# A change to a kernel

A Trainium2 kernel in raw Bass. Each change is traced through the code before it is run; then its result is given, and at the end why.

## The inputs

From the reference program:

~~~python
kernel_name = 'mk_conv_preact_d1_conv_nchw768_r2_e411df'
_drawn_inputs = setup_inputs
def setup_inputs(seed: int=0):
    np.random.seed(seed)
    _w = jnp.asarray
    def _rec_inputs():
        import jax
        import jax.numpy as jnp
        _gk = jax.random.key(seed)
        x = -0.0002221 + 1 * jax.random.normal(jax.random.fold_in(_gk, 1), (32, 384, 32, 32), jnp.float32)
        return x
    x = _rec_inputs()
    def _L0_conv_setup():
        import jax, jax.numpy as jnp
        import numpy as np
        DIM = 384
        HEADS = 12
        B, C, H, W = (32, DIM, 32, 32)
        key = jax.random.key(seed)
        k1, k2, k3, k4 = jax.random.split(key, 4)
        x = jax.random.normal(k1, (B, C, H, W), dtype=jnp.float32)
        scale = 1.0 / np.sqrt(DIM)
        qkv_w = jax.random.normal(k2, (DIM, DIM), dtype=jnp.float32) * scale
        temp = jnp.ones((HEADS, 1), dtype=jnp.float32)
        out_w = jax.random.normal(k3, (DIM, DIM), dtype=jnp.float32) * scale
        out_b = jax.random.normal(k4, (DIM,), dtype=jnp.float32) * 0.01
        return {'x': x, 'qkv_w': qkv_w, 'temp': temp, 'out_w': out_w, 'out_b': out_b}
    _L0_conv_all = _L0_conv_setup()
    _L0_conv_in = {k: v for k, v in _L0_conv_all.items() if k in ('qkv_w', 'temp', 'out_w', 'out_b')}
    del _L0_conv_all
    return {'x': x, 'L0_conv_qkv_w': _L0_conv_in['qkv_w'], 'L0_conv_temp': _L0_conv_in['temp'], 'L0_conv_out_w': _L0_conv_in['out_w'], 'L0_conv_out_b': _L0_conv_in['out_b']}
def setup_inputs(seed=0):
    import zlib
    import numpy as np
    out = dict(_drawn_inputs(seed))
    spreads = {'L0_conv_temp': (1.0, 0.6)}
    factors = {'L0_conv_out_b': 6.263}
    for name, (base, spread) in spreads.items():
        noise = np.random.default_rng([zlib.crc32(name.encode()), seed]).standard_normal(out[name].shape)
        drawn = base * np.exp(spread * noise) if base else spread * noise
        out[name] = jnp.asarray(drawn.astype(out[name].dtype))
    for name, factor in factors.items():
        out[name] = (out[name] * factor).astype(out[name].dtype)
    return out
~~~

## The kernel

This version passes the check below.

~~~python
from contextlib import ExitStack
import concourse.bass as bass
from concourse import mybir
ALU = mybir.AluOpType
ACT = mybir.ActivationFunctionType
F32 = mybir.dt.float32
F32R = mybir.dt.float32r
I32 = mybir.dt.int32
AX_X = mybir.AxisListType.X
P = 128
GROUPS = 32
GN_EPS = 1e-5
NORM_FLOOR = 1e-12
SUM_FLOOR = 1e-8
SLOTS = 4
BANK = 512
QUAD = 32
RSQRT_SEED = 0x5F3759DF
NEWTON = 3
GN_MEASURED, GN_AGGREGATED, GN_VARIANCES, GN_STEPS = 1, 2, 8, 13 + 3 * NEWTON
HEADSUM_STEPS = 4
SM_SHIFTED, SM_PI, SM_PI_SUM, SM_STEPS = 3, 6, 7, 11
U_STEPS = 4
class Image:
    def __init__(self, number, slot):
        self.number, self.slot = number, slot % SLOTS
    def __add__(self, n):
        return Image(self.number + n, self.slot + n)
    def __sub__(self, n):
        return self + -n
    def follows(self, n):
        return not isinstance(self.number, int) or self.number >= n
    def counts(self, each, more=0):
        return self.number * each + more
    def of(self, dram):
        known = isinstance(self.number, int)
        return dram[self.number] if known else dram[bass.ds(self.number, 1)].squeeze(0)
FIRST = Image(0, 0)
def conv_attention(nc, x, qkv_w, temp, out_w, out_b, y):
    B, C, H, W = x.shape
    N = H * W
    HEADS = temp.shape[0]
    D = C // HEADS
    T = C // P
    HPT = P // D
    HALVES = N // BANK
    BLOCKS = N // P
    QUADS = P // QUAD
    PER_GROUP = C // GROUPS // T
    assert D == QUAD and T * P == C and HALVES * BANK == N and PER_GROUP * GROUPS == P
    x_img = x.rearrange("b (p t) h w -> b p (t h w)", t=T)
    y_img = y.rearrange("b (p t) h w -> b p (t h w)", t=T)
    with ExitStack() as ctx:
        def sb(name, shape, dt=F32):
            return ctx.enter_context(nc.sbuf_tensor(name, shape, dt))
        def pb(name, shape):
            return ctx.enter_context(nc.psum_tensor(name, shape, F32))
        def sem(name):
            return ctx.enter_context(nc.semaphore(name))
        X = sb("X", [P, SLOTS, T * N])
        XN = sb("XN", [P, T, N])
        XH = sb("XH", [P, T, N], F32R)
        XL = sb("XL", [P, T, N], F32R)
        WV = sb("WV", [P, 2, T, N])
        WS = sb("WS", [P, 2, T, N])
        UH = sb("UH", [P, T, N], F32R)
        UL = sb("UL", [P, T, N], F32R)
        W1H = sb("W1H", [P, T, C], F32R)
        W1L = sb("W1L", [P, T, C], F32R)
        W2H = sb("W2H", [P, T, C], F32R)
        W2L = sb("W2L", [P, T, C], F32R)
        identity = sb("identity", [P, P])
        head_mask = sb("head_mask", [P, T, QUAD])
        ones = sb("ones", [P, P])
        temp_row = sb("temp_row", [1, HEADS])
        temp_o = sb("temp_o", [P, T])
        bias = sb("bias", [P, T])
        stats = sb("stats", [P, T * HALVES, 6])
        wait_cell = sb("wait_cell", [P, 1])
        part_mv = sb("part_mv", [P, 2, QUAD])
        turned_mv = sb("turned_mv", [P, 2, QUAD])
        gsum = sb("gsum", [P, QUAD // PER_GROUP])
        dmean = sb("dmean", [P, QUAD])
        dmean2 = sb("dmean2", [P, QUAD])
        spread = sb("spread", [P, QUAD])
        gvarsum = sb("gvarsum", [P, QUAD // PER_GROUP])
        gvar = sb("gvar", [P, QUAD // PER_GROUP])
        seed = sb("seed", [P, QUAD // PER_GROUP])
        root = sb("root", [P, QUAD // PER_GROUP])
        root_t = sb("root_t", [P, 2, QUAD // PER_GROUP])
        turned_norm = sb("turned_norm", [P, 2, QUAD])
        norm = sb("norm", [P, 2, 2, QUAD])
        sumsq = sb("sumsq", [P, T])
        inv = sb("inv", [P, 3, T])
        headsum = sb("headsum", [P, T, QUAD])
        ST = sb("ST", [P, BLOCKS, QUAD])
        smax = sb("smax", [P, BLOCKS])
        SE = sb("SE", [P, BLOCKS, HEADS])
        EX = sb("EX", [P, BLOCKS, HEADS])
        ssum = sb("ssum", [P, BLOCKS])
        srec = sb("srec", [P, BLOCKS])
        PI = sb("PI", [P, HEADS, BLOCKS])
        pi_sum = sb("pi_sum", [P, HEADS])
        PIT = sb("PIT", [HEADS * BLOCKS, P])
        PIB = sb("PIB", [P, T, N])
        pick = sb("pick", [P, T, HEADS])
        pi_tot = sb("pi_tot", [P, 3, T])
        dots = sb("dots", [P, 3, T])
        pi_dram = nc.dram_tensor("pi", [HEADS, N], F32).ap()
        acc = pb("acc", [P, T, N])
        scores = pb("scores", [P, BANK])
        turned_pi = scores[0:HEADS * BLOCKS, N // QUADS:N // QUADS + P]
        small = pb("small", [P, BANK])
        tot_ps = small[:, 0:HEADS]
        temp_ps = scores[:, 0:HEADS]
        first_loaded = [sem(f"first_loaded_{t}") for t in range(T)]
        x_loaded = sem("x_loaded")
        y_stored = sem("y_stored")
        w1_loaded = sem("w1_loaded")
        w2_loaded = sem("w2_loaded")
        consts_loaded = sem("consts_loaded")
        masks_step = sem("masks_step")
        ones_set = sem("ones_set")
        temp_spread = sem("temp_spread")
        temp_kept = sem("temp_kept")
        weights_turned = sem("weights_turned")
        weights_hi = sem("weights_hi")
        weights_lo = sem("weights_lo")
        gn_step = sem("gn_step")
        xn_done = sem("xn_done")
        xh_done = sem("xh_done")
        xl_done = sem("xl_done")
        m1_done = sem("m1_done")
        squared = sem("squared")
        w_kept = sem("w_kept")
        headsum_step = sem("headsum_step")
        scores_done = sem("scores_done")
        sm_step = sem("sm_step")
        exp_done = sem("exp_done")
        pi_turned = sem("pi_turned")
        pi_kept = sem("pi_kept")
        pi_written = sem("pi_written")
        tot_done = sem("tot_done")
        pi_spread = [sem(f"pi_spread_{t}") for t in range(T)]
        u_step = sem("u_step")
        uh_done = sem("uh_done")
        ul_done = sem("ul_done")
        m2_done = sem("m2_done")
        y_done = sem("y_done")
        def turned(k):
            return acc[:, k // 2, (k % 2) * BANK:(k % 2) * BANK + C]
        raw_w1 = WV[:, 0].rearrange("p t n -> p (t n)")[:, 0:T * C].rearrange("p (t c) -> p t c", t=T)
        raw_w2 = WS[:, 0].rearrange("p t n -> p (t n)")[:, 0:T * C]
        def has(j):
            return not isinstance(j.number, int) or 0 <= j.number < B
        def norm_of(j):
            return norm[:, j.slot % 2, 0, 0:1], norm[:, j.slot % 2, 1, 0:1]
        def w_tile(j, t):
            return WV[:, j.slot % 2, t, :]
        def square_tile(j, t):
            return WS[:, j.slot % 2, t, :]
        def x_tile(j, t):
            return X[:, j.slot, t * N:(t + 1) * N]
        def pipeline(eng, step, first, last):
            loop_first, loop_end = 2, B - 2
            assert (loop_end - loop_first) % SLOTS == 0
            for i in range(first, loop_first):
                step(Image(i, i))
            with eng.Fori(loop_first, loop_end - SLOTS + 1, SLOTS) as i:
                for k in range(SLOTS):
                    step(Image(i + k, loop_first + k))
            for i in range(loop_end, last + 1):
                step(Image(i, i))
        block = ctx.enter_context(nc.Block())
        @block.sync
        def _(sp):
            def load(j):
                if has(j):
                    if j.follows(2):
                        sp.wait_ge(x_loaded, j.counts(16, -16))
                    sp.dma_start(X[:, j.slot, :], j.of(x_img)).then_inc(x_loaded, 16)
            for t in range(T):
                sp.dma_start(x_tile(FIRST, t), FIRST.of(x_img)[:, t * N:(t + 1) * N]).then_inc(first_loaded[t], 16)
            sp.dma_start(raw_w1, qkv_w.rearrange("(t p) c -> p t c", t=T)).then_inc(w1_loaded, 16)
            sp.dma_start(raw_w2, out_w.rearrange("(p t) o -> p (t o)", t=T)).then_inc(w2_loaded, 16)
            for j in range(1, SLOTS):
                load(Image(j, j))
            def store(j, t):
                if has(j):
                    sp.wait_ge(y_done, j.counts(T, t + 1))
                    sp.dma_start(j.of(y_img)[:, t * N:(t + 1) * N], x_tile(j, t)).then_inc(y_stored, 16)
            def spread_pi(j):
                if has(j):
                    sp.wait_ge(pi_kept, j.counts(1, 1))
                    sp.dma_start(pi_dram.rearrange("h (b n) -> (h b) n", n=P), PIT[:]).then_inc(pi_written, 16)
                    sp.wait_ge(pi_written, j.counts(16, 16))
                    for t in range(T):
                        sp.dma_start(PIB[:, t, :], pi_dram[t * HPT:(t + 1) * HPT].unsqueeze(1).to_broadcast([HPT, D, N]))\
                            .then_inc(pi_spread[t], 16)
            def step(i):
                store(i - 2, 2)
                if has(i - 2) and has(i + 2):
                    sp.wait_ge(y_stored, (i - 2).counts(T * 16, T * 16))
                    load(i + 2)
                spread_pi(i)
                store(i - 1, 0)
                store(i - 1, 1)
            pipeline(sp, step, 0, B + 1)
            sp.wait_ge(y_stored, B * T * 16)
        @block.gpsimd
        def _(pool):
            pool.memset(identity[:], 0.0).then_inc(masks_step, 1)
            pool.memset(head_mask[:], 1.0).then_inc(masks_step, 1)
            pool.wait_ge(masks_step, 2)
            pool.affine_select(out=identity[:], in_=identity[:], compare_op=ALU.not_equal, fill=1.0, base=0,
                               pattern=[[-1, P]], channel_multiplier=1).then_inc(masks_step, 1)
            pool.affine_select(out=head_mask[:], in_=head_mask[:], compare_op=ALU.is_ge, fill=0.0, base=0,
                               pattern=[[P, T], [-D, QUAD]], channel_multiplier=1).then_inc(masks_step, 1)
            pool.wait_ge(masks_step, 4)
            pool.affine_select(out=head_mask[:], in_=head_mask[:], compare_op=ALU.is_ge, fill=0.0, base=D - 1,
                               pattern=[[-P, T], [D, QUAD]], channel_multiplier=-1).then_inc(masks_step, 1)
            def u_lo(j, t):
                if has(j):
                    pool.wait_ge(uh_done, j.counts(T, t + 1))
                    if j.follows(1):
                        pool.wait_ge(m2_done, j.counts(T))
                    pool.tensor_tensor(UL[:, t, :], w_tile(j, t), UH[:, t, :].bitcast(F32),
                                       ALU.subtract).then_inc(ul_done, 1)
            def x_lo(j, t):
                if has(j) and j.follows(1):
                    pool.wait_ge(xn_done, j.counts(T, t + 1))
                    pool.wait_ge(xh_done, j.counts(T, t + 1))
                    pool.wait_ge(m1_done, j.counts(T))
                    pool.tensor_tensor(XL[:, t, :], XN[:, t, :], XH[:, t, :].bitcast(F32),
                                       ALU.subtract).then_inc(xl_done, 1)
            def step(i):
                for t in range(T):
                    u_lo(i - 1, t)
                for t in range(T):
                    x_lo(i + 1, t)
            pipeline(pool, step, 0, B)
        @block.scalar
        def _(act):
            act.dma_start(temp_row[:], temp.rearrange("h a -> a h")).then_inc(consts_loaded, 16)
            act.dma_start(bias[:], out_b.rearrange("(p t) -> p t", t=T)).then_inc(consts_loaded, 16)
            for k in range(2 * T):
                act.wait_ge(weights_turned, k + 1)
                act.activation(W1H[:, k, :] if k < T else W2H[:, k - T, :], turned(k), ACT.Copy,
                               scale=1.0 if k < T else -1.0).then_inc(weights_hi, 1)
            def step(i):
                def u_hi(t):
                    j = i - 1
                    if has(j):
                        act.wait_ge(u_step, U_STEPS * j.counts(T, t + 1))
                        if j.follows(1):
                            act.wait_ge(m2_done, j.counts(T))
                        if j.follows(1):
                            act.wait_ge(ul_done, j.counts(T, t + 1 - T))
                        act.activation(UH[:, t, :], w_tile(j, t), ACT.Copy).then_inc(uh_done, 1)
                def square_w(t):
                    if has(i):
                        act.wait_ge(m1_done, i.counts(T, t + 1))
                        if i.follows(2):
                            act.wait_ge(u_step, U_STEPS * i.counts(T, t + 1 - 2 * T))
                            act.wait_ge(scores_done, i.counts(1, -1))
                        if i.follows(1):
                            act.wait_ge(headsum_step, i.counts(HEADSUM_STEPS))
                        act.activation(square_tile(i, t), acc[:, t, :], ACT.Square,
                                       accum_out=sumsq[:, t:t + 1]).then_inc(squared, 1)
                def keep_w(t):
                    if has(i):
                        act.wait_ge(m1_done, i.counts(T, t + 1))
                        if i.follows(2):
                            act.wait_ge(uh_done, i.counts(T, t + 1 - 2 * T))
                            act.wait_ge(ul_done, i.counts(T, t + 1 - 2 * T))
                        act.activation(w_tile(i, t), acc[:, t, :], ACT.Copy).then_inc(w_kept, 1)
                def normalise(t):
                    j = i + 1
                    if has(j) and j.follows(1):
                        rstd_j, shift_j = norm_of(j)
                        act.wait_ge(gn_step, j.counts(GN_STEPS, GN_STEPS))
                        act.wait_ge(xl_done, j.counts(T, t + 1 - T))
                        act.activation(XN[:, t, :], x_tile(j, t), ACT.Identity, bias=shift_j,
                                       scale=rstd_j).then_inc(xn_done, 1)
                def x_hi(t):
                    j = i + 1
                    if has(j):
                        rstd_j, shift_j = norm_of(j)
                        act.wait_ge(gn_step, j.counts(GN_STEPS, GN_STEPS))
                        if j.follows(1):
                            act.wait_ge(m1_done, j.counts(T))
                            act.wait_ge(xl_done, j.counts(T, t + 1 - T))
                        act.activation(XH[:, t, :], x_tile(j, t), ACT.Identity, bias=shift_j,
                                       scale=rstd_j).then_inc(xh_done, 1)
                def exponentials():
                    if has(i):
                        act.wait_ge(sm_step, i.counts(SM_STEPS, SM_SHIFTED))
                        act.activation(EX[:], SE[:], ACT.Exp).then_inc(exp_done, 1)
                def keep_pi():
                    if has(i):
                        act.wait_ge(pi_turned, i.counts(1, 1))
                        if i.follows(1):
                            act.wait_ge(pi_written, i.counts(16))
                        act.activation(PIT[:], turned_pi, ACT.Copy).then_inc(pi_kept, 1)
                square_w(0)
                keep_w(0)
                u_hi(0)
                square_w(1)
                u_hi(1)
                keep_w(1)
                u_hi(2)
                square_w(2)
                keep_w(2)
                normalise(0)
                x_hi(0)
                exponentials()
                normalise(1)
                keep_pi()
                x_hi(1)
                normalise(2)
                x_hi(2)
            pipeline(act, step, -1, B)
        @block.tensor
        def _(pe):
            def turn_weights(ks):
                columns1 = raw_w1.rearrange("p o (c k) -> p k o c", k=T)
                columns2 = raw_w2.rearrange("p (m o c) -> p o m c", m=T, o=T)
                for k in ks:
                    for m in range(T):
                        raw = columns1[:, k, m, :] if k < T else columns2[:, k - T, m, :]
                        last = pe.transpose(turned(k)[:, m * P:(m + 1) * P], raw, identity[:])
                    last.then_inc(weights_turned, 1)
            def term(out, m, left, right, n, k):
                w, r = left[n == 1], right[n == 2]
                for h in range(HALVES):
                    last = pe.matmul(out[:, h * BANK:(h + 1) * BANK], w[:, k, m * P:(m + 1) * P],
                                     r[:, k, h * BANK:(h + 1) * BANK], start=(n == 0 and k == 0),
                                     stop=(n == 2 and k == T - 1))
                return last
            def product(out, m, left, right, before, inside):
                order = [(n, k) for k in range(T) for n in (0, 1)] + [(2, k) for k in range(T)]
                for n, k in order:
                    before(n, k)
                    if (n, k) in inside:
                        inside[n, k]()
                    last = term(out, m, left, right, n, k)
                return last
            def first_product(i, t):
                def before(n, k):
                    if t == 0 and n == 0:
                        pe.wait_ge(xh_done, i.counts(T, k + 1))
                    if t == 0 and n == 2:
                        pe.wait_ge(xl_done, i.counts(T, k + 1))
                if has(i):
                    if i.follows(2):
                        pe.wait_ge(y_done, i.counts(T, t + 1 - 2 * T))
                    elif i.follows(1):
                        pe.wait_ge(squared, i.counts(T, t + 1 - T))
                        pe.wait_ge(w_kept, i.counts(T, t + 1 - T))
                    product(acc[:, t, :], t, (W1H, W1L), (XH, XL), before, {}).then_inc(m1_done, 1)
            def second_product(j, t, inside):
                def before(n, k):
                    if t == 0 and n == 0:
                        pe.wait_ge(uh_done, j.counts(T, k + 1))
                    if t == 0 and n == 2:
                        pe.wait_ge(ul_done, j.counts(T, k + 1))
                if not has(j):
                    for other in inside.values():
                        other()
                    return
                pe.wait_ge(squared, (j + 1).counts(T, t + 1))
                pe.wait_ge(w_kept, (j + 1).counts(T, t + 1))
                product(acc[:, t, :], t, (W2H, W2L), (UH, UL), before, inside).then_inc(m2_done, 1)
            def last_product(j):
                for k in range(T):
                    last_k = k == T - 1
                    for n, t in [(n, t) for n in (0, 1) for t in range(T)] + [(2, t) for t in range(T)]:
                        if n == 0 and t == 0:
                            pe.wait_ge(uh_done, j.counts(T, k + 1))
                        if n == 2 and t == 0:
                            pe.wait_ge(ul_done, j.counts(T, k + 1))
                        if n == 0 and k == 0:
                            pe.wait_ge(y_done, j.counts(T, t + 1 - T))
                        last = term(acc[:, t, :], t, (W2H, W2L), (UH, UL), n, k)
                        if n == 2 and last_k:
                            last.then_inc(m2_done, 1)
            def head_sums(i):
                if not has(i):
                    return
                pe.wait_ge(headsum_step, i.counts(HEADSUM_STEPS, HEADSUM_STEPS))
                pe.wait_ge(squared, i.counts(T, T))
                if i.follows(1):
                    pe.wait_ge(sm_step, i.counts(SM_STEPS, 1 - SM_STEPS))
                if i.follows(1):
                    pe.wait_ge(pi_kept, i.counts(1))
                for t in range(T):
                    for q in range(QUADS):
                        block_q = square_tile(i, t).rearrange("p (b q r) -> p q b r", q=QUADS, r=QUAD)[:, q]
                        last = pe.matmul(scores[q * QUAD:(q + 1) * QUAD, 0:N // QUADS], headsum[:, t, :],
                                         block_q, start=(t == 0), stop=(t == T - 1))
                last.then_inc(scores_done, 1)
            def pi_sums(i):
                if has(i):
                    pe.wait_ge(sm_step, i.counts(SM_STEPS, SM_PI_SUM))
                    pe.matmul(tot_ps, ones[:], pi_sum[:], start=True, stop=True).then_inc(tot_done, 1)
            def turn_pi(i):
                if has(i):
                    pe.wait_ge(sm_step, i.counts(SM_STEPS, SM_PI))
                    pe.transpose(turned_pi, PI[:].rearrange("p h b -> p (h b)"), identity[:]).then_inc(pi_turned, 1)
            def step(i):
                if not has(i) and has(i - 1):
                    last_product(i - 1)
                    return
                for t in range(T):
                    first_product(i, t)
                second_product(i - 1, 0, {(2, 0): lambda: head_sums(i)})
                second_product(i - 1, 1, {(1, 1): lambda: turn_pi(i), (2, 0): lambda: pi_sums(i)})
                second_product(i - 1, 2, {})
            pe.wait_ge(masks_step, 5)
            pe.wait_ge(w1_loaded, 16)
            turn_weights(range(T))
            pe.wait_ge(w2_loaded, 16)
            turn_weights(range(T, 2 * T))
            pe.wait_ge(consts_loaded, 32)
            pe.wait_ge(ones_set, 1)
            pe.matmul(temp_ps, ones[0:1, :], temp_row[0:1, :], start=True, stop=True).then_inc(temp_spread, 1)
            pe.wait_ge(weights_lo, 2 * T)
            pipeline(pe, step, 0, B)
        @block.vector
        def _(dve):
            def at_channels(out, per_head):
                return dve.tensor_tensor(out, head_mask[:, :, 0:HEADS],
                                         per_head.unsqueeze(1).to_broadcast([P, T, HEADS]), ALU.mult)
            dve.memset(ones[:], 1.0).then_inc(ones_set, 1)
            dve.memset(part_mv[:], 0.0).then_inc(ones_set, 1)
            def weights_lower():
                for k in range(2 * T):
                    dve.wait_ge(weights_hi, k + 1)
                    hi, lo = (W1H[:, k, :], W1L[:, k, :]) if k < T else (W2H[:, k - T, :], W2L[:, k - T, :])
                    dve.scalar_tensor_tensor(lo, turned(k), 1.0 if k < T else -1.0, hi.bitcast(F32), ALU.mult,
                                             ALU.subtract).then_inc(weights_lo, 1)
                dve.wait_ge(temp_spread, 1)
                at_channels(pick[:], temp_ps).then_inc(temp_kept, 1)
                dve.wait_ge(temp_kept, 1)
                dve.tensor_reduce(temp_o[:], pick[:], AX_X, ALU.add).then_inc(temp_kept, 1)
            def chain(semaphore, base):
                done = [0]
                def link(instruction, follows=True):
                    done[0] += 1
                    instruction.then_inc(semaphore, 1)
                    if follows:
                        dve.wait_ge(semaphore, base + done[0])
                return link
            def group_stats(j, tiles):
                if not has(j):
                    return
                if j.follows(1):
                    dve.wait_ge(x_loaded, j.counts(16))
                for t in tiles:
                    if not j.follows(1):
                        dve.wait_ge(first_loaded[t], 16)
                    for h in range(HALVES):
                        last = dve.bn_stats(stats[:, t * HALVES + h, :], x_tile(j, t)[:, h * BANK:(h + 1) * BANK])
                    if t == T - 1:
                        last.then_inc(gn_step, 1)
            def group_moments(j):
                if not has(j):
                    return
                dve.wait_ge(gn_step, j.counts(GN_STEPS, GN_MEASURED))
                dve.memset(wait_cell[:], 0.0)
                dve.bn_aggr(part_mv[:, :, 0], stats[:].rearrange("p k s -> p (k s)")).then_inc(gn_step, 1)
            def over_groups(row):
                return row.rearrange("p (g k) -> p g k", k=PER_GROUP)
            def to_partitions(row):
                return row.unsqueeze(2).to_broadcast([P, QUAD // PER_GROUP, PER_GROUP])
            def group_variances(j):
                if not has(j):
                    return
                link = chain(gn_step, j.counts(GN_STEPS, GN_AGGREGATED))
                dve.wait_ge(gn_step, j.counts(GN_STEPS, GN_AGGREGATED))
                link(dve.transpose(turned_mv[:].rearrange("p k q -> p (k q)"), part_mv[:].rearrange("p k q -> p (k q)")))
                link(dve.tensor_reduce(gsum[:], over_groups(turned_mv[:, 0, :]), AX_X, ALU.add))
                link(dve.scalar_tensor_tensor(over_groups(dmean[:]), to_partitions(gsum[:]), 1.0 / PER_GROUP,
                                              over_groups(turned_mv[:, 0, :]), ALU.mult, ALU.subtract))
                link(dve.tensor_tensor(dmean2[:], dmean[:], dmean[:], ALU.mult))
                link(dve.tensor_tensor(spread[:], dmean2[:], turned_mv[:, 1, :], ALU.add))
                link(dve.tensor_reduce(gvarsum[:], over_groups(spread[:]), AX_X, ALU.add), follows=False)
            def group_norm(j):
                if not has(j):
                    return
                link = chain(gn_step, j.counts(GN_STEPS, GN_VARIANCES))
                dve.wait_ge(gn_step, j.counts(GN_STEPS, GN_VARIANCES))
                link(dve.tensor_scalar(gvar[:], gvarsum[:], 1.0 / PER_GROUP, GN_EPS, ALU.mult, ALU.add))
                link(dve.tensor_scalar(seed[:].bitcast(I32), gvar[:].bitcast(I32), 1, None, ALU.logical_shift_right))
                link(dve.tensor_scalar(root[:].bitcast(I32), seed[:].bitcast(I32), -1.0, float(RSQRT_SEED),
                                       ALU.mult, ALU.add))
                for n in range(NEWTON):
                    link(dve.scalar_tensor_tensor(root_t[:, 0, :], root[:], -0.5, root[:], ALU.mult, ALU.mult))
                    link(dve.tensor_tensor(root_t[:, 1, :], root_t[:, 0, :], gvar[:], ALU.mult))
                    if n < NEWTON - 1:
                        link(dve.scalar_tensor_tensor(root[:], root_t[:, 1, :], 1.5, root[:], ALU.add, ALU.mult))
                link(dve.scalar_tensor_tensor(over_groups(turned_norm[:, 0, :]), to_partitions(root_t[:, 1, :]), 1.5,
                                              to_partitions(root[:]), ALU.add, ALU.mult))
                link(dve.scalar_tensor_tensor(over_groups(turned_norm[:, 1, :]), to_partitions(gsum[:]),
                                              -1.0 / PER_GROUP, over_groups(turned_norm[:, 0, :]), ALU.mult, ALU.mult))
                if j.follows(2):
                    dve.wait_ge(xn_done, j.counts(T, -T))
                    dve.wait_ge(xh_done, j.counts(T, -T))
                link(dve.transpose(norm[:, j.slot % 2].rearrange("p k q -> p (k q)"),
                                   turned_norm[:].rearrange("p k q -> p (k q)")), follows=False)
            def normalise_first():
                rstd_j, shift_j = norm_of(FIRST)
                dve.wait_ge(gn_step, GN_STEPS)
                for t in range(T):
                    dve.tensor_scalar(XN[:, t, :], x_tile(FIRST, t), rstd_j, shift_j, ALU.mult, ALU.add)\
                        .then_inc(xn_done, 1)
                    dve.wait_ge(xn_done, t + 1)
                    dve.wait_ge(xh_done, t + 1)
                    dve.tensor_tensor(XL[:, t, :], XN[:, t, :], XH[:, t, :].bitcast(F32), ALU.subtract)\
                        .then_inc(xl_done, 1)
            def head_sum_weights(j):
                if not has(j):
                    return
                link = chain(headsum_step, j.counts(HEADSUM_STEPS))
                dve.wait_ge(squared, j.counts(T, T))
                link(dve.tensor_scalar(inv[:, 0, :], sumsq[:], NORM_FLOOR ** 2, None, ALU.max))
                link(dve.reciprocal(inv[:, 1, :], inv[:, 0, :]))
                if not j.follows(1):
                    dve.wait_ge(temp_kept, 2)
                link(dve.tensor_tensor(inv[:, 2, :], inv[:, 1, :], temp_o[:], ALU.mult))
                if j.follows(1):
                    dve.wait_ge(scores_done, j.counts(1))
                link(dve.tensor_tensor(headsum[:], head_mask[:],
                                       inv[:, 2, :].unsqueeze(2).to_broadcast([P, T, QUAD]), ALU.mult), follows=False)
            def softmax_shift(j):
                if not has(j):
                    return
                link = chain(sm_step, j.counts(SM_STEPS))
                dve.wait_ge(scores_done, j.counts(1, 1))
                link(dve.transpose(ST[:].rearrange("p b h -> p (b h)"), scores[:, 0:N // QUADS]))
                link(dve.tensor_reduce(smax[:], ST[:, :, 0:HEADS], AX_X, ALU.max))
                link(dve.tensor_tensor(SE[:], ST[:, :, 0:HEADS],
                                       smax[:].unsqueeze(2).to_broadcast([P, BLOCKS, HEADS]), ALU.subtract),
                     follows=False)
            def softmax_divide(j):
                if not has(j):
                    return
                link = chain(sm_step, j.counts(SM_STEPS, SM_SHIFTED))
                dve.wait_ge(exp_done, j.counts(1, 1))
                link(dve.tensor_reduce(ssum[:], EX[:], AX_X, ALU.add))
                link(dve.reciprocal(srec[:], ssum[:]))
                if j.follows(1):
                    dve.wait_ge(pi_turned, j.counts(1))
                link(dve.tensor_tensor(PI[:].rearrange("p h b -> p b h"), EX[:], srec[:].unsqueeze(2).to_broadcast([P, BLOCKS, HEADS]), ALU.mult))
                if j.follows(1):
                    dve.wait_ge(tot_done, j.counts(1))
                link(dve.tensor_reduce(pi_sum[:], PI[:], AX_X, ALU.add), follows=False)
            def pi_totals(j):
                if not has(j):
                    return
                link = chain(sm_step, j.counts(SM_STEPS, SM_PI_SUM))
                dve.wait_ge(tot_done, j.counts(1, 1))
                link(at_channels(pick[:], tot_ps))
                link(dve.tensor_reduce(pi_tot[:, 0, :], pick[:], AX_X, ALU.add))
                link(dve.tensor_scalar(pi_tot[:, 1, :], pi_tot[:, 0, :], SUM_FLOOR, None, ALU.add))
                link(dve.reciprocal(pi_tot[:, 2, :], pi_tot[:, 1, :]))
            def weigh(j, t):
                if not has(j):
                    return
                link = chain(u_step, U_STEPS * j.counts(T, t))
                dve.wait_ge(pi_spread[t], j.counts(16, 16))
                dve.wait_ge(squared, j.counts(T, t + 1))
                dve.wait_ge(w_kept, j.counts(T, t + 1))
                dve.wait_ge(scores_done, j.counts(1, 1))
                link(dve.tensor_tensor_reduce(square_tile(j, t), PIB[:, t, :], square_tile(j, t), 1.0, 0.0, ALU.mult, ALU.add,
                                              dots[:, 0, t:t + 1]))
                link(dve.tensor_scalar(dots[:, 1, t:t + 1], dots[:, 0, t:t + 1], pi_tot[:, 2, t:t + 1], 1.0,
                                       ALU.mult, ALU.add))
                link(dve.reciprocal(dots[:, 2, t:t + 1], dots[:, 1, t:t + 1]))
                link(dve.scalar_tensor_tensor(w_tile(j, t), w_tile(j, t), dots[:, 2, t:t + 1], PIB[:, t, :], ALU.mult,
                                              ALU.mult), follows=False)
            def finish(j, t):
                if not has(j):
                    return
                dve.wait_ge(m2_done, j.counts(T, t + 1))
                dve.scalar_tensor_tensor(x_tile(j, t), acc[:, t, :], bias[:, t:t + 1], x_tile(j, t),
                                         ALU.add, ALU.add).then_inc(y_done, 1)
            def step(i):
                weigh(i - 1, 0)
                finish(i - 2, 2)
                weigh(i - 1, 1)
                weigh(i - 1, 2)
                if i.follows(0):
                    group_norm(i + 1)
                head_sum_weights(i)
                group_stats(i + 2, [0])
                softmax_shift(i)
                softmax_divide(i)
                group_stats(i + 2, range(1, T))
                group_moments(i + 2)
                finish(i - 1, 0)
                pi_totals(i)
                finish(i - 1, 1)
                group_variances(i + 2)
            group_stats(FIRST, range(T))
            dve.wait_ge(ones_set, 2)
            group_moments(FIRST)
            group_variances(FIRST)
            group_norm(FIRST)
            weights_lower()
            normalise_first()
            pipeline(dve, step, -1, B + 1)
_INS = ["x", "L0_conv_qkv_w", "L0_conv_temp", "L0_conv_out_w", "L0_conv_out_b"]
def kernel(**inputs):
    import numpy as _np
    import concourse.bacc as _bacc
    from concourse import mybir as _mybir
    from concourse.bass_utils import run_bass_kernel_spmd as _run
    nc = _bacc.Bacc("TRN2", target_bir_lowering=False, num_devices=1)
    arrays, args = {}, []
    for name in _INS:
        a = _np.ascontiguousarray(inputs[name])
        arrays[f"in_{name}"] = a
        args.append(nc.dram_tensor(f"in_{name}", a.shape, _mybir.dt.from_np(a.dtype), kind="ExternalInput").ap())
    shape = arrays["in_x"].shape
    args.append(nc.dram_tensor("out_y", shape, _mybir.dt.float32, kind="ExternalOutput").ap())
    conv_attention(nc, *args)
    r = _run(nc, [arrays], core_ids=[0])
    return r.results[0]["out_y"]
~~~

## The check

Each version is built for the chip and then run in the instruction-level simulator with its race detector on. The run must end, and the outputs must be finite and agree with the reference within bounds. A version can fail by a data race, a semaphore race, a deadlock, NaN or inf, wrong values, a read of memory that it has not written, or a refusal by the build. The simulator fills memory that was never written with NaN and refuses most reads of bytes that still belong to an earlier tile. The race detector takes semaphore waits and drains, with what follows from them, as order. Queue order serves between TensorE's matmuls and transposes, except in the row-tile case below; on another engine it does not order a compute instruction's write after an earlier compute instruction's read, whatever the distance. It also counts as data races, when nothing orders them, two engines on one PSUM bank and 32-partition quadrant, reads included; two matmuls from different row tiles of one tiling mode into one bank and quadrant; and two Pool instructions in which different Q7 cores both read or both write the same 16 partitions, the cores being counted from each operand's start partition. A wait on an engine's compute instruction covers its earlier compute instructions. Most reads of SBUF or PSUM bytes last written under another tensor's name are refused, padding included.

## Change 1, to the kernel above

~~~diff
--- before.py
+++ after.py
@@ -112,7 +112,7 @@
         turned_pi = scores[0:HEADS * BLOCKS, N // QUADS:N // QUADS + P]
         small = pb("small", [P, BANK])
         tot_ps = small[:, 0:HEADS]
-        temp_ps = scores[:, 0:HEADS]
+        temp_ps = scores[:, C:C + HEADS]
         first_loaded = [sem(f"first_loaded_{t}") for t in range(T)]
         x_loaded = sem("x_loaded")
         y_stored = sem("y_stored")
@@ -148,7 +148,10 @@
         m2_done = sem("m2_done")
         y_done = sem("y_done")
         def turned(k):
-            return acc[:, k // 2, (k % 2) * BANK:(k % 2) * BANK + C]
+            if k in (T, T + 1):
+                return (scores, small)[k - T][:, 0:C]
+            bank = k if k < T else T * HALVES - 1
+            return acc[:, bank // HALVES, (bank % HALVES) * BANK:(bank % HALVES) * BANK + C]
         raw_w1 = WV[:, 0].rearrange("p t n -> p (t n)")[:, 0:T * C].rearrange("p (t c) -> p t c", t=T)
         raw_w2 = WS[:, 0].rearrange("p t n -> p (t n)")[:, 0:T * C]
         def has(j):
@@ -276,7 +279,7 @@
                         act.activation(w_tile(i, t), acc[:, t, :], ACT.Copy).then_inc(w_kept, 1)
                 def normalise(t):
                     j = i + 1
-                    if has(j) and j.follows(1):
+                    if has(j) and j.follows(2):
                         rstd_j, shift_j = norm_of(j)
                         act.wait_ge(gn_step, j.counts(GN_STEPS, GN_STEPS))
                         act.wait_ge(xl_done, j.counts(T, t + 1 - T))
@@ -352,6 +355,8 @@
                     if t == 0 and n == 2:
                         pe.wait_ge(xl_done, i.counts(T, k + 1))
                 if has(i):
+                    if not i.follows(1) and t == T - 1:
+                        pe.wait_ge(weights_lo, 2 * T)
                     if i.follows(2):
                         pe.wait_ge(y_done, i.counts(T, t + 1 - 2 * T))
                     elif i.follows(1):
@@ -416,15 +421,16 @@
                 second_product(i - 1, 0, {(2, 0): lambda: head_sums(i)})
                 second_product(i - 1, 1, {(1, 1): lambda: turn_pi(i), (2, 0): lambda: pi_sums(i)})
                 second_product(i - 1, 2, {})
+            pe.wait_ge(consts_loaded, 32)
+            pe.wait_ge(ones_set, 1)
+            pe.matmul(temp_ps, ones[0:1, :], temp_row[0:1, :], start=True, stop=True).then_inc(temp_spread, 1)
             pe.wait_ge(masks_step, 5)
             pe.wait_ge(w1_loaded, 16)
             turn_weights(range(T))
             pe.wait_ge(w2_loaded, 16)
+            pe.wait_ge(temp_kept, 1)
             turn_weights(range(T, 2 * T))
-            pe.wait_ge(consts_loaded, 32)
-            pe.wait_ge(ones_set, 1)
-            pe.matmul(temp_ps, ones[0:1, :], temp_row[0:1, :], start=True, stop=True).then_inc(temp_spread, 1)
-            pe.wait_ge(weights_lo, 2 * T)
+            pe.wait_ge(weights_lo, T)
             pipeline(pe, step, 0, B)
         @block.vector
         def _(dve):
@@ -433,16 +439,12 @@
                                          per_head.unsqueeze(1).to_broadcast([P, T, HEADS]), ALU.mult)
             dve.memset(ones[:], 1.0).then_inc(ones_set, 1)
             dve.memset(part_mv[:], 0.0).then_inc(ones_set, 1)
-            def weights_lower():
-                for k in range(2 * T):
+            def weights_lower(ks):
+                for k in ks:
                     dve.wait_ge(weights_hi, k + 1)
                     hi, lo = (W1H[:, k, :], W1L[:, k, :]) if k < T else (W2H[:, k - T, :], W2L[:, k - T, :])
                     dve.scalar_tensor_tensor(lo, turned(k), 1.0 if k < T else -1.0, hi.bitcast(F32), ALU.mult,
                                              ALU.subtract).then_inc(weights_lo, 1)
-                dve.wait_ge(temp_spread, 1)
-                at_channels(pick[:], temp_ps).then_inc(temp_kept, 1)
-                dve.wait_ge(temp_kept, 1)
-                dve.tensor_reduce(temp_o[:], pick[:], AX_X, ALU.add).then_inc(temp_kept, 1)
             def chain(semaphore, base):
                 done = [0]
                 def link(instruction, follows=True):
@@ -508,12 +510,16 @@
                     dve.wait_ge(xh_done, j.counts(T, -T))
                 link(dve.transpose(norm[:, j.slot % 2].rearrange("p k q -> p (k q)"),
                                    turned_norm[:].rearrange("p k q -> p (k q)")), follows=False)
-            def normalise_first():
-                rstd_j, shift_j = norm_of(FIRST)
-                dve.wait_ge(gn_step, GN_STEPS)
+            def normalise(j):
+                rstd_j, shift_j = norm_of(j)
+                dve.wait_ge(gn_step, j.counts(GN_STEPS, GN_STEPS))
                 for t in range(T):
-                    dve.tensor_scalar(XN[:, t, :], x_tile(FIRST, t), rstd_j, shift_j, ALU.mult, ALU.add)\
+                    if j.follows(1):
+                        dve.wait_ge(xl_done, j.counts(T, t + 1 - T))
+                    dve.tensor_scalar(XN[:, t, :], x_tile(j, t), rstd_j, shift_j, ALU.mult, ALU.add)\
                         .then_inc(xn_done, 1)
+            def lower_first():
+                for t in range(T):
                     dve.wait_ge(xn_done, t + 1)
                     dve.wait_ge(xh_done, t + 1)
                     dve.tensor_tensor(XL[:, t, :], XN[:, t, :], XH[:, t, :].bitcast(F32), ALU.subtract)\
@@ -592,6 +598,8 @@
                 weigh(i - 1, 2)
                 if i.follows(0):
                     group_norm(i + 1)
+                if i.follows(0) and not i.follows(1):
+                    normalise(i + 1)
                 head_sum_weights(i)
                 group_stats(i + 2, [0])
                 softmax_shift(i)
@@ -602,13 +610,20 @@
                 pi_totals(i)
                 finish(i - 1, 1)
                 group_variances(i + 2)
+            dve.wait_ge(temp_spread, 1)
+            dve.wait_ge(masks_step, 5)
+            at_channels(pick[:], temp_ps).then_inc(temp_kept, 1)
+            dve.wait_ge(temp_kept, 1)
+            dve.tensor_reduce(temp_o[:], pick[:], AX_X, ALU.add).then_inc(temp_kept, 1)
             group_stats(FIRST, range(T))
             dve.wait_ge(ones_set, 2)
             group_moments(FIRST)
             group_variances(FIRST)
             group_norm(FIRST)
-            weights_lower()
-            normalise_first()
+            weights_lower(range(T))
+            normalise(FIRST)
+            lower_first()
+            weights_lower(range(T, 2 * T))
             pipeline(dve, step, -1, B + 1)
 _INS = ["x", "L0_conv_qkv_w", "L0_conv_temp", "L0_conv_out_w", "L0_conv_out_b"]
 def kernel(**inputs):
~~~

### Trace

1. The hunks, in order.
 - `temp_ps` moves from `scores[:, 0:12]` to `scores[:, 384:396]`.
 - `turned(k)` is remapped: k=3 to `scores`, k=4 to `small`, k=0,1,2 to `acc` banks 0,1,2, k=5 to `acc` bank 5.
 - ScalarE `normalise` now covers only j ≥ 2 (XN, `xn_done`).
 - `first_product` gains a wait on `weights_lo` 6 for image 0, t=2.
 - TensorE startup: the temp matmul comes first, `temp_kept` ≥ 1 is waited for before the W2 transposes, and the pipeline starts after `weights_lo` 3.
 - `weights_lower(ks)` is split and loses the temp part.
 - `normalise_first` is split into VectorE `normalise(j)` and `lower_first`.
 - VectorE `step` adds `normalise(i + 1)` at i=0.
 - The VectorE prologue is reordered, with the temp part first and a wait on `masks_step` 5.

2. Geometry. C=384, N=1024, T=3, HALVES=2, BANK=512. `acc` takes six banks, `scores` and `small` one each. Bank 5 is `acc[:, 2, 512:896]`, k=1 is `acc[:, 0, 512:896]` and k=2 is `acc[:, 1, 0:384]`. Every slice stays inside one 512-column bank. `temp_ps` at columns 384 to 395 is disjoint from turned(3) at 0 to 383. No memory is added.

3. Can the temp matmul start with unwritten operands, or share `scores` with a reader? It waits `consts_loaded` 32, both DMAs in full, and `ones_set` 1, the first memset on VectorE. VectorE waits `temp_spread` 1 before `at_channels(pick[:], temp_ps)`. `head_mask` is finished by Pool's fifth increment, and the new `masks_step` 5 supplies what the old position got through the weight chain. turned(3) writes the same bank, but TensorE waits `temp_kept` 1, which is incremented by the instruction that reads `temp_ps`. That wait also covers the completion of the K=1 matmul, so its smaller row tile does not matter. The PSUM page of the Trainium skill says a first matmul clears bits and not data, and by then the data has been consumed anyway.

4. Startup deadlock? TensorE needs ScalarE's DMAs and VectorE's first memset, and neither waits on anything. VectorE then needs `temp_spread`, after which it runs stats and group norm for image 0 on `first_loaded`. `weights_lower(range(3))` needs `weights_hi` 1 to 3, which needs `weights_turned` 1 to 3, from W1 loading and the masks. ScalarE then needs `weights_turned` 4 to 6, which needs `w2_loaded` and `temp_kept` 1, already passed by VectorE. ScalarE step -1 runs `x_hi` on `gn_step` 22. `lower_first` waits `xh_done` 1 to 3 and proceeds. `weights_lower(range(3, 6))` follows. TensorE at image 0, t=2 waits `weights_lo` 6; nothing VectorE does before that needs `m1_done`. There is no cycle.

5. Bank ownership at image 0. t=0 writes banks 0 and 1, t=1 writes 2 and 3. turned(0), (1), (2) lie in banks 0, 1, 2. `weights_lo` 3 means VectorE has read them, and each such read waited on `weights_hi`, so ScalarE's reads are over too. The reads still possible are of banks 6, 7 and 5. t=2 writes 4 and 5, after `weights_lo` 6. `head_sums(0)` into `scores` and `pi_sums(0)` into `small` come later on TensorE, behind that same wait. ScalarE reading turned(k+1) while VectorE reads turned(k) always concerns two different banks: 0/1, 1/2, 2/6, 6/7, 7/5. No collision remains.

6. Weight operands. `first_product(0, 0)` reads from k=0,1,2 of W1H and W1L, and `weights_lo` 3 covers k=0,1,2 of both. W2H and W2L are first read in `second_product(0, ...)` at step 1, after `weights_lo` 6. Could raw weights be overwritten early? `raw_w2` is in `WS[:, 0]` and `raw_w1` in `WV[:, 0]`. Their first overwrites are `square_w(0)` and `keep_w(0)` at i=0, behind `m1_done` 1, and the transposes precede that matmul on TensorE. Closed.

7. `xn_done` accounting. Image 0 gives 1 to 3 and image 1 gives 4 to 6, both on VectorE; image 2 onward comes from ScalarE. `i.follows(0) and not i.follows(1)` holds only for i=0; loop images have non-integer numbers, so `follows(1)` is true there. ScalarE takes j=2 at i=1, the last step before the loop. Can ScalarE's seventh increment satisfy a Pool wait for 4, 5 or 6? ScalarE first waits `gn_step` 66, completed by `group_norm(2)` in VectorE step 1, after all of `normalise(1)` in step 0. The increments are ordered, so no mixed meeting occurs.

8. `normalise(1)` itself. `group_norm(1)` ends at `gn_step` 44 (GN_STEPS = 22), and the wait is counts(22,22) = 44. X slot 1 is visible, since `group_stats(1)` in step -1 waited `x_loaded` 16. XN[:, t] is overwritten after `xl_done` 1, 2, 3, VectorE's own subtractions from image 0. Pool's increments for image 1 follow `m1_done` 3, hence follow `xl_done` 3, so they cannot stand in. Nothing here waits on later work.

9. Later overwrites of what `normalise` reads. Queue order alone would not count for a VectorE write after a read.
 - norm slot 0: `group_norm(2)` waits `xn_done` 3 and `xh_done` 3.
 - norm slot 1: `group_norm(3)` waits `xn_done` 6 and `xh_done` 6.
 - x_tile(1, t): `finish(1, t)` waits `m2_done`. That follows image 1's first product, which waits for `xl_done` of image 1, and Pool raised that only after `xn_done` 4 to 6.
 - XN for image 2 from ScalarE: waits `xl_done` 4+t, Pool's read of image 1.

10. `lower_first` with all three XN writes ahead of it: each subtraction waits `xn_done` t+1 and `xh_done` t+1, and the tiles are distinct. `pick` and `temp_o`: the reduce gives `temp_kept` 2, awaited in `head_sum_weights(0)` before the next write of `pick` in `pi_totals(0)`.

11. Values. Image 1's XN now comes from a VectorE multiply and add while XH comes from ScalarE's affine. The ScalarE page of the Trainium skill gives that affine one rounding, so XN may differ in the last bit. XL is XN minus XH, so the sum still reproduces XN, exactly as for image 0. The effect is at fp32 rounding. W2's sign scale of -1 is unchanged for k ≥ 3.

12. Weighing. The riskiest access is the image 0 product at t=2 into bank 5, where turned(5) is still being read; `pe.wait_ge(weights_lo, 2 * T)` closes it. Next is the handover of `xn_done` between engines, closed by `gn_step` 66. No fault was found on any schedule, so a pass is forecast.

Verdict before the run: it passes the check (chance of passing: 93 in 100).

### Result

The version passed the check.

## Why change 1 passed

A near version failed with a data race:

~~~text
RaceCondition: Single-core race (core 0)
READ(head_mask) without proper synchronization with prior op WRITE(head_mask) which is Pool instruction #10, but this READ is only synchronized with Pool instructions through #4.
Prior Instruction I-342 :  PL TensorScalarAffineSelect wait:S[masks_step]>=4 out=[dt.float32@head_mask_set:[[96, 128], [1, 96]]] in=[R[Pool_zero], dt.float32@head_mask_set:[[96, 128], [1, 96]]] base=31 pattern=[[-128, 3], [32, 32]] channel_multiplier=-1 compare_op=AluOpType.is_ge fill_value=nan  update:S[masks_step]++1
[cut]
~~~

From that version to this one:

~~~diff
--- before.py
+++ after.py
@@ -612,4 +612,5 @@
                 group_variances(i + 2)
             dve.wait_ge(temp_spread, 1)
+            dve.wait_ge(masks_step, 5)
             at_channels(pick[:], temp_ps).then_inc(temp_kept, 1)
             dve.wait_ge(temp_kept, 1)
~~~

The weak point is the early read of `head_mask`. Pool builds it with three instructions, the last being an `affine_select` that waits for `masks_step` 4 and raises it to 5. `at_channels(pick[:], temp_ps)` reads it on VectorE.

Before the change, that read stood after the loop in `weights_lower`. There, `dve.wait_ge(weights_hi, k + 1)` led through ScalarE's `weights_turned` wait to TensorE's `pe.wait_ge(masks_step, 5)`, so the mask was finished.

Now the read opens the VectorE prologue. `temp_spread` comes from a matmul that waits only for `consts_loaded` and `ones_set`, and neither involves the mask. `dve.wait_ge(masks_step, 5)` restores the order.

The near version differs by exactly that line. Its message names READ(`head_mask`) against Pool instruction #10, synchronized only through #4. The printed writer has base 31, a wait for `masks_step` 4 and pattern `[[-128, 3], [32, 32]]`, which is the last `affine_select` on `head_mask`. The reading instruction is cut from the message, so `at_channels` is likely, and the one-line difference supports it. The deciding rule is the check's: a cross-engine read needs semaphore order after the write. The architecture page likewise says that engines synchronize only through semaphores.

The trace in hindsight. Step 3 decided it. It said that `masks_step` 5 "supplies what the old position got through the weight chain", which is the order whose absence the near version's message reports. Step 12 ranks the bank 5 access as riskiest and does not name the mask, but step 3 had closed it. The recounts hold: GN_STEPS 13 + 9 = 22, `gn_step` 44 and 66, `xn_done` 1 to 3 and then 4 to 6, `xl_done` 4+t for image 2. The pass settles for the checker the startup order, the PSUM bank sharing and the `xn_done` handover, and shows the rounding of step 11 within bounds. A run on a chip: not run.

To carry over. When a read is moved ahead of a chain of waits at startup, list every operand the chain covered indirectly, constants built by another engine included, and find for each a wait that still reaches its last writer.
